# Mixture-of-experts layer, decayed multi-head attention, then the experts layer again

A Trainium2 kernel in Tile, and a series of changes to it. Each change is traced through the code, then its result is given.

Each experts layer splits its tokens into six chunks. For a chunk, `route` normalizes rows into `xn` tiles and computes router logits, `slots` turns them into row numbers, `scatter` writes the rows to the DRAM buffer `xs` by indirect DMA, `experts` runs the gated expert matmuls per 128-row tile, and `combine` gathers and adds the results. `weave` interleaves `experts(c)` with `scatter(c + 1)`, `combine(c - 1)` and the routing of chunk `c + 2`, each at its own pace. The `InOrder` wrappers keep each engine's wrapped instructions in program order, a manual edge puts every scatter behind `self.gp.last`, and Tile supplies slots and semaphores. Attention runs between the two layers, and a guard on the weights selects a general version that overwrites its result when needed.

## The inputs

The reference program's inputs, by name, type and shape:

~~~text
L0_attn_x: float32 [16, 1024, 256]
L0_attn_W_q: float32 [256, 256]
L0_attn_W_k: float32 [256, 256]
L0_attn_W_v: float32 [256, 256]
L0_attn_W_o: float32 [256, 256]
L0_attn_W_down_kv: float32 [256, 64]
L0_attn_W_up_k: float32 [64, 256]
L0_attn_W_up_v: float32 [64, 256]
L0_ffn_router_w: float32 [256, 8]
L0_ffn_router_b: float32 [8]
L0_ffn_we_gate: float32 [8, 256, 256]
L0_ffn_we_up: float32 [8, 256, 256]
L0_ffn_we_down: float32 [8, 256, 256]
~~~

## The kernel

This version passes the check below. Parts that the changes do not touch are left out, as marked.

~~~python
from collections import deque
from contextlib import ExitStack
import numpy as np
import concourse.bass as bass
import concourse.tile as tile
from concourse import mybir
from concourse.bass import IndirectOffsetOnAxis, ds
F32 = mybir.dt.float32
F32R = mybir.dt.float32r
I32 = mybir.dt.int32
AF = mybir.ActivationFunctionType
ALU = mybir.AluOpType
AX = mybir.AxisListType
PSUM = bass.MemoryType.PSUM
DRAM = bass.MemoryType.DRAM
PE = mybir.EngineType.PE
NO_SYNC = mybir.DependencyInfo(mybir.DependencyClass.NoSync, mybir.DependencyReason.DATA)
P = 128
D = 256
E = 8
S = 1024
H = 16
HD = 16
LAM = 0.01
EPS = 1e-5
VW = HD + 1
def constants():
    k = np.arange(P)
    nt = ntiles(max(CHUNKS))
    ti = np.broadcast_to(np.arange(nt, dtype=np.float32)[None, :, None], (1, nt, E)).reshape(1, nt * E)
    i = np.arange(S, dtype=np.float64) - S // 2
    tab = np.stack([np.exp(LAM * i), np.exp(-LAM * i)])
    dd = np.exp(-2 * LAM * np.maximum(k[:, None] - k[None, :], 0))
    c = np.arange(2 * S - P)
    return {
        "c_ident": np.eye(P, dtype=np.float32),
        "c_tri": (k[:, None] < k[None, :]).astype(np.float32),
        "c_ti": np.ascontiguousarray(ti),
        "c_decay": tab.astype(np.float32),
        "c_diag": dd.astype(np.float32),
        "c_toep": (np.exp(-LAM * np.abs(k[:, None] - (c[None, :] - (S - P)))) / 16).astype(np.float32),
        "c_blk": (k[:, None] // HD == k[None, :] // HD).astype(np.float32),
    }
class InOrder:
    def __init__(self, tc, eng):
        self.tc, self.eng, self.last = tc, eng, None
    def __getattr__(self, nm):
        f = getattr(self.eng, nm)
        def g(*a, **k):
            r = f(*a, **k)
            self.tc.keep_in_program_order(r)
            self.last = r.ins
            return r
        return g
def ntiles(ct):
    return (2 * ct) // P + E - 1
class Moe:
    def __init__(self, tc, ctx, ins, chunks, tag, xs, ys):
        self.tc, self.nc, self.ins, self.chunks, self.tag = tc, tc.nc, ins, chunks, tag
        self.xs, self.ys = xs, ys
        self.info = {}
        nc = tc.nc
        self.pe, self.ve, self.ac, self.gp = (InOrder(tc, e) for e in (nc.tensor, nc.vector, nc.scalar, nc.gpsimd))
        mk = lambda n, b, **k: ctx.enter_context(tc.tile_pool(name=n + tag, bufs=b, **k))
        self.cp = mk("cp", 1)
        self.px = mk("px", 5)
        self.pn = mk("pn", 10)
        self.pr = mk("pr", 2)
        self.p3 = mk("p3", 3)
        self.p4 = mk("p4", 4)
        self.pc = mk("pc", 2)
        self.ps_t = mk("ps_t", 3, space=PSUM)
        self.ps_g = mk("ps_g", 2, space=PSUM)
        self.ps_y = mk("ps_y", 1, space=PSUM)
        self.ps_r = mk("ps_r", 2, space=PSUM)
        cp = self.cp
        t = tag
        self.ident = cp.tile([P, P], F32, name="ident" + t)
        nc.sync.dma_start(self.ident, ins["c_ident"])
        self.tri = cp.tile([P, P], F32, name="tri" + t)
        nc.sync.dma_start(self.tri, ins["c_tri"])
        self.ones = cp.tile([P, P], F32, name="ones" + t)
        nc.vector.memset(self.ones, 1.0)
        self.rw = cp.tile([P, 2, E], F32, name="rw" + t)
        nc.sync.dma_start(self.rw, ins["L0_ffn_router_w"].rearrange("(k p) e -> p k e", p=P))
        self.rb = cp.tile([P, E], F32, name="rb" + t)
        nc.sync.dma_start(self.rb, ins["L0_ffn_router_b"].unsqueeze(0).to_broadcast([P, E]))
        nt = ins["c_ti"].shape[1] // E
        self.ti = cp.tile([1, nt, E], F32, name="ti" + t)
        nc.sync.dma_start(self.ti.rearrange("p n e -> p (n e)"), ins["c_ti"])
        self.desc = cp.tile([P, E], F32, name="desc" + t)
        for e in range(E):
            nc.vector.memset(self.desc[:, e : e + 1], float(E - e))
        self.mhalf = cp.tile([P, 4], F32, name="mhalf" + t)
        nc.vector.memset(self.mhalf, -0.5)
        self.W1 = cp.tile([P, E, 2, 2, 512], F32R, name="W1" + t)
        self.W2 = cp.tile([P, E, 2, 2, D], F32R, name="W2" + t)
    def load_weights(self):
        nc = self.nc
        ins = self.ins
        W1f = self.W1.rearrange("p e h k n -> p (e h k n)")
        W2f = self.W2.rearrange("p e h k n -> p (e h k n)")
        self.W1f, self.W2f = W1f, W2f
        for e in range(E):
            wa = self.pn.tile([P, 4, D], F32, name="xn" + self.tag)
            for j, nm in enumerate(("L0_ffn_we_gate", "L0_ffn_we_up")):
                nc.scalar.dma_start(
                    wa.rearrange("p (k j) n -> p k j n", j=2)[:, :, j, :], ins[nm][e].rearrange("(k p) n -> p k n", p=P)
                )
            wb = self.pn.tile([P, 4, D], F32, name="xn" + self.tag)
            nc.scalar.dma_start(wb[:, 0:2], ins["L0_ffn_we_down"][e].rearrange("(k p) n -> p k n", p=P))
            for src, dst in (
                (wa.rearrange("p (k j) n -> p k (j n)", j=2), self.W1[:, e]),
                (wb[:, 0:2], self.W2[:, e]),
            ):
                self.ac.activation(dst[:, 0], src, AF.Copy)
                self.ve.tensor_tensor(dst[:, 1], src, dst[:, 0].bitcast(F32), ALU.subtract)
            yield
    def n_route(self, c):
        return self.chunks[c][1] // 256 + 8
    def routed(self, c, xin):
        yield from self.route(c, xin)
        yield from self.slots(c)
    def n_routed(self, c):
        return self.n_route(c) + 14
    def n_scatter(self, c):
        return self.chunks[c][1] // 128
    def n_combine(self, c):
        return self.chunks[c][1] // 128 + 4
    def route(self, c, xin):
        nc = self.nc
        c0, ct = self.chunks[c]
        G = ct // P
        t = self.tag
        MG = max(n for _, n in self.chunks) // P
        lg = self.pr.tile([P, MG, E], F32, name="lg" + t)[:, :G]
        xts, xns, mvs, rss, xTs = {}, [], {}, {}, {}
        def load(u):
            r0 = c0 + (u // 2) * 512
            xts[u] = self.px.tile([P, 2, D], F32, name="xt" + t)
            nc.sync.dma_start(xts[u], xin[r0 : r0 + 512, :].rearrange("(p a) d -> p a d", a=4)[:, (u % 2) * 2 : (u % 2) * 2 + 2])
        def stats(u):
            st = self.p3.tile([P, 2, 6], F32, name="st" + t)
            mv = self.p4.tile([P, 2, 2], F32, name="mv" + t)
            for a in range(2):
                self.ve.bn_stats(st[:, a], xts[u][:, a])
                self.ve.bn_aggr(mv[:, a], st[:, a])
            ve = self.p4.tile([P, 2], F32, name="ve" + t)
            self.ve.tensor_scalar(ve, mv[:, :, 1], EPS, None, ALU.add)
            rs = self.p4.tile([P, 2], F32, name="rs" + t)
            self.gp.tensor_tensor(rs, ve, self.mhalf[:, :2], ALU.pow)
            mvs[u], rss[u] = mv, rs
        def norm(u):
            if u % 2 == 0:
                xns.append(self.pn.tile([P, 4, D], F32, name="xn" + t))
            mv, rs = mvs.pop(u), rss.pop(u)
            for a in range(2):
                self.ve.tensor_scalar(
                    xns[-1][:, (u % 2) * 2 + a], xts[u][:, a], mv[:, a, 0:1], rs[:, a : a + 1], ALU.subtract, ALU.mult
                )
        def trans(u):
            tp = self.ps_t.tile([P, 4, P], F32, name="tp" + t)
            for a in range(2):
                for k in range(2):
                    self.pe.transpose(tp[:, a * 2 + k], xns[u // 2][:, (u % 2) * 2 + a, k * P : k * P + P], self.ident)
            xTs[u] = self.p3.tile([P, 4, P], F32, name="xT" + t, bufs=3)
            self.ac.activation(xTs[u], tp, AF.Copy)
        def logits(u):
            xT = xTs.pop(u)
            lp = self.ps_r.tile([P, 2, E], F32, name="lp" + t, tag="rr" + t)
            for a in range(2):
                for k in range(2):
                    self.pe.matmul(lp[:, a], xT[:, a * 2 + k], self.rw[:, k], start=(k == 0), stop=(k == 1), skip_group_check=True)
            self.ve.tensor_tensor(lg[:, u * 2 : u * 2 + 2], lp, self.rb.unsqueeze(1).to_broadcast([P, 2, E]), ALU.add)
        self.info[c] = (lg, xns)
        yield from pipe(ct // 256, [(load, 0), (stats, 2), (norm, 4), (trans, 5), (logits, 7)])
    def slots(self, c):
        nc, tc = self.nc, self.tc
        ct = self.chunks[c][1]
        G = ct // P
        NT = ntiles(ct)
        t = self.tag
        pr = self.pr
        MG = max(n for _, n in self.chunks) // P
        MNT = ntiles(max(n for _, n in self.chunks))
        lg, xns = self.info[c]
        V = self.ve
        f3 = lambda nm, tag=None: pr.tile([P, MG, E], F32, name=nm + t, tag=(tag or nm) + t, bufs=1)[:, :G]
        f2 = lambda nm, dt=F32, b=1: pr.tile([P, MG], dt, name=nm + t, bufs=b)[:, :G]
        f1 = lambda nm, dt=F32: pr.tile([P, E], dt, name=nm + t, bufs=1)
# ... lines 191 to 225 left out
        pre = self.ps_r.tile([P, MG, E], F32, name="pre" + t, tag="rr" + t)[:, :G]
        self.pe.matmul(pre, self.tri, ohs, start=True, stop=True)
        cnt = self.ps_r.tile([P, MG, E], F32, name="cnt" + t, tag="rr" + t)[:, :G]
# ... lines 229 to 253 left out
        for j, s in enumerate((1, 2, 4)):
            a, b = ca[j], ca[j + 1]
            V.tensor_copy(b[:, :s], a[:, :s])
            V.tensor_tensor(b[:, s:], a[:, s:], a[:, : E - s], ALU.add)
        end = ca[3]
        base = f1("base")
        V.tensor_tensor(base, end, tl, ALU.subtract)
        V.tensor_scalar(base, base, float(P), None, ALU.mult)
        V.tensor_tensor(pos, pos, bg(base), ALU.add)
        yield
        sl = []
        for j in range(2):
            pj = f3("pj", "eq")
            V.tensor_tensor(pj, oh[j], pos, ALU.mult)
            sf = f2("sf")
            V.tensor_reduce(sf, pj, AX.X, ALU.add)
            si = f2(f"slot{j}", I32, 4)
            V.tensor_copy(si, sf)
            sl.append(si)
            yield
        cmp = pr.tile([1, MNT, E], F32, name="cmp" + t, bufs=1)[:, :NT]
        V.tensor_tensor(cmp, self.ti[:, :NT], end[0:1].unsqueeze(1).to_broadcast([1, NT, E]), ALU.is_ge)
        ef = pr.tile([1, MNT], F32, name="ef" + t, bufs=1)[:, :NT]
        V.tensor_reduce(ef, cmp, AX.X, ALU.add)
        ei = pr.tile([1, MNT, 2], I32, name="ei" + t, bufs=3)[:, :NT]
        V.tensor_scalar(ei[:, :, 0], ef, float(E - 1), 2048.0, ALU.min, ALU.mult)
        V.tensor_scalar(ei[:, :, 1], ef, float(E - 1), 1024.0, ALU.min, ALU.mult)
        yield
        self.info[c] = (sl, w1, w2, ei, xns)
    def scatter(self, c):
        nc, tc = self.nc, self.tc
        ct = self.chunks[c][1]
        sl, xns = self.info[c][0], self.info[c][4]
        xs = self.xs[c % 2]
        grp = f"sc{self.tag}{c}"
        first = True
        for g in range(ct // 512):
            for a in range(4):
                for j in range(2):
                    col = g * 4 + a
                    r = nc.gpsimd.indirect_dma_start(
                        out=xs[0 : ntiles(ct) * P, :],
                        out_offset=IndirectOffsetOnAxis(ap=sl[j][:, col : col + 1], axis=0),
                        in_=xns[g][:, a, :],
                        in_offset=None,
                    )
                    if self.gp.last is not None:
                        tc.add_manual_dep(r.ins, self.gp.last.name, NO_SYNC, reason="program order")
                    if not first:
                        tc.declare_no_dep(r.ins, group=grp, reason="slots are distinct")
                    tc.add_to_no_dep_group(grp, r.ins)
                    first = False
                yield
    def experts(self, c):
        nc = self.nc
        t = self.tag
        _, ct = self.chunks[c]
        NT = ntiles(ct)
        ei = self.info[c][3]
# ... lines 313 to 315 left out
        def load(i):
            n = min(2, NT - i)
            x = self.p3.tile([P, 2, D], F32, name="xe" + t, bufs=2)
            nc.sync.dma_start(x[:, :n], xs[i * P : (i + n) * P, :].rearrange("(a p) d -> p a d", p=P))
            for j in range(n):
                xl[i + j] = x[:, j]
        def split(src, nm):
            hi = self.p3.tile([P, 2, P], F32R, name=nm + "h" + t, bufs=3 if nm == "h" else 2)
            lo = self.p3.tile([P, 2, P], F32R, name=nm + "l" + t, bufs=3 if nm == "h" else 2)
            self.ac.activation(hi, src, AF.Copy)
            self.ve.tensor_tensor(lo, src, hi.bitcast(F32), ALU.subtract)
            return hi, lo
        def tpx(i):
            tp = self.ps_t.tile([P, 4, P], F32, name="tp" + t)[:, :2]
            x = xl.pop(i)
            for k in range(2):
                self.pe.transpose(tp[:, k], x[:, k * P : k * P + P], self.ident)
            st[i] = [split(tp, "x")]
        def mm(ps, hl, wf, off, n):
            hi, lo = hl
            seq = [(hi, 0, 0), (hi, 0, 1), (hi, 1, 0), (hi, 1, 1), (lo, 0, 0), (lo, 0, 1)]
            for q, (s, w, k) in enumerate(seq):
                self.pe.matmul(
                    ps, s[:, k], wf[:, ds(off + (w * 2 + k) * n, n)], start=(q == 0), stop=(q == 5)
                )
        def gu(i):
            o1 = regs[i, 0]
            ps = self.ps_g.tile([P, 512], F32, name="gu" + t)
            mm(ps, st[i][0], self.W1f, o1, 512)
            sg = self.p3.tile([P, D], F32, name="sg" + t)
            self.ac.activation(sg, ps[:, :D], AF.Silu)
            self.ve.tensor_tensor(sg, ps[:, D:], sg, ALU.mult)
            st[i].append(sg)
        def tph(i):
            tp = self.ps_t.tile([P, 4, P], F32, name="tp" + t)[:, :2]
            for k in range(2):
                self.pe.transpose(tp[:, k], st[i][1][:, k * P : k * P + P], self.ident)
            st[i].append(split(tp, "h"))
        def dn(i):
            o2 = regs[i, 1]
            ps = self.ps_y.tile([P, D], F32, name="yp" + t)
            mm(ps, st[i][2], self.W2f, o2, D)
            y = self.p3.tile([P, D], F32, name="y" + t)
            self.ac.activation(y, ps, AF.Copy)
            nc.sync.dma_start(ys[i * P : (i + 1) * P, :], y)
            del st[i]
# ... lines 362 to 364 left out
        def rl(i):
            for j in range(2):
                regs[i, j] = nc.values_load(
                    ei[0:1, i, j : j + 1], engines=[PE], min_val=0, max_val=7 * (2048, 1024)[j],
                    skip_runtime_bounds_check_because="the expert number is clamped on chip")
        for i in range(-1, NT + 3):
            if i % 2 == 1 and i + 3 < NT:
                load(i + 3)
            if 0 <= i + 1 < NT:
                tpx(i + 1)
                rl(i + 1)
            if 0 <= i - 2 < NT:
                tph(i - 2)
            if 0 <= i < NT:
                gu(i)
            if 0 <= i - 3 < NT:
                dn(i - 3)
            yield
    def combine(self, c, xin, xout):
        nc = self.nc
        t = self.tag
        c0, ct = self.chunks[c]
        sl, w1, w2 = self.info[c][:3]
        ys = self.ys[c % 2]
        xts, yts = {}, {}
        def gather(n):
            if n % 2 == 0:
                r0 = c0 + (n // 4) * 512
                xts[n // 2] = self.pc.tile([P, 2, D], F32, name="xc" + t, bufs=3)
                nc.sync.dma_start(xts[n // 2], xin[r0 : r0 + 512, :].rearrange("(p a) d -> p a d", a=4)[:, n % 4 : n % 4 + 2])
            for j in range(2):
                yts[n, j] = self.pc.tile([P, D], F32, name=f"yt{j}" + t, bufs=5)
                self.gp.indirect_dma_start(
                    out=yts[n, j][:, :], out_offset=None, in_=ys[0 : ntiles(ct) * P, :],
                    in_offset=IndirectOffsetOnAxis(ap=sl[j][:, n : n + 1], axis=0),
                )
        def add(n):
            xt = xts[n // 2]
            for j, w in enumerate((w1, w2)):
                self.ve.scalar_tensor_tensor(xt[:, n % 2], yts.pop((n, j)), w[:, n : n + 1], xt[:, n % 2], ALU.mult, ALU.add)
            if n % 2 == 1:
                r0 = c0 + (n // 4) * 512
                o = xout[r0 : r0 + 512, :].rearrange("(p a) d -> p a d", a=4)
                nc.sync.dma_start(o[:, n % 4 - 1 : n % 4 + 1], xt)
        yield from pipe(ct // P, [(gather, 0), (add, 4)])
def pipe(n, stages):
    for i in range(n + stages[-1][1]):
        for f, lag in reversed(stages):
            if 0 <= i - lag < n:
                f(i - lag)
        yield
def drain(gen):
    for _ in gen:
        pass
def later(f, *a):
    yield from f(*a)
def weave(main, n, others):
    done = [0] * len(others)
    for i, _ in enumerate(main):
        f = (i + 1) / n
        for k, (g, m, a, b) in enumerate(others):
            while done[k] < m * min(1.0, (f - a) / (b - a)):
                done[k] += 1
                next(g, None)
    for g, *_ in others:
        drain(g)
def chain(*gens):
    for g in gens:
        yield from g
def moe(tc, ins, xin, xout, chunks, tag, xs, ys, fresh):
    nc = tc.nc
    with ExitStack() as ctx:
        m = Moe(tc, ctx, ins, chunks, tag, xs, ys)
        n = len(chunks)
        def prefill(k, r0, r1):
            for r in range(r0, r1, 256):
                e = min(256, r1 - r) // P
                nc.sync.dma_start(xs[k][r : r + e * P, :].rearrange("(a p) d -> p a d", p=P), z[:, :e])
        rows = [ntiles(x) * P for _, x in chunks]
        r0 = m.route(0, xin)
        next(r0)
        if fresh:
            z = m.p3.tile([P, 2, D], F32, name="xe" + tag, bufs=2)
            nc.vector.memset(z, 0.0)
            prefill(0, 0, rows[0])
        weave(r0, m.n_route(0), [(m.load_weights(), 8, 0.0, 1.0)])
        drain(m.slots(0))
        weave(m.scatter(0), m.n_scatter(0), [(m.routed(1, xin), m.n_routed(1), 0.0, 1.0)])
        if fresh:
            prefill(1, 0, max(rows[1::2]))
            prefill(0, rows[0], max(rows[0::2]))
        for c in range(n):
            others = []
            if c + 1 < n:
                others.append((m.scatter(c + 1), m.n_scatter(c + 1), 0.0, 0.9))
            if c > 0:
                others.append((m.combine(c - 1, xin, xout), m.n_combine(c - 1), 0.0, 0.93))
            if c + 2 < n:
                others.append((m.route(c + 2, xin), m.n_route(c + 2), 0.0, 0.82))
                others.append((later(m.slots, c + 2), 14, 0.82, 0.97))
            weave(m.experts(c), ntiles(chunks[c][1]) + 4, others)
        drain(m.combine(n - 1, xin, xout))
class Attn:
    def __init__(self, tc, ctx, ins, nb, xin, xout, tag="B"):
        self.tc, self.nc, self.ins, self.nb, self.xin, self.xout = tc, tc.nc, ins, nb, xin, xout
        nc = tc.nc
        self.pe = InOrder(tc, nc.tensor)
        mk = lambda n, b, **k: ctx.enter_context(tc.tile_pool(name=n + tag, bufs=b, **k))
        self.cp = cp = mk("cp", 1)
        self.t1 = mk("t1", 1)
        self.t2 = mk("t2", 2)
        self.pp = mk("pp", 6)
        self.dp = mk("dp", 2, space=DRAM)
        self.ps_s = mk("ps_s", 3, space=PSUM)
        self.ps_o = mk("ps_o", 1, space=PSUM)
        self.ps_m = mk("ps_m", 1, space=PSUM)
        L = lambda n: ins["L0_attn_" + n]
        self.ident = cp.tile([P, P], F32, name="identB")
        nc.sync.dma_start(self.ident, ins["c_ident"])
        self.diag = cp.tile([P, P], F32, name="diagB")
        nc.sync.dma_start(self.diag, ins["c_diag"])
        self.mhalf = cp.tile([P, 2], F32, name="mhalfB")
        nc.vector.memset(self.mhalf, -0.5)
        self.tab = cp.tile([P, 2, S], F32, name="tabB")
        for v in range(2):
            nc.sync.dma_start(self.tab[:, v], ins["c_decay"][1 - v : 2 - v, :].to_broadcast([P, S]))
        def split(dst_h, dst_l, src):
            nc.scalar.activation(dst_h, src, AF.Copy)
            nc.vector.tensor_tensor(dst_l, src, dst_h.bitcast(F32), ALU.subtract)
        def wload(nm, src_ap, shape, scale=None):
            st = self.t1.tile(shape, F32, name="wst", tag="ah")
            nc.sync.dma_start(st, src_ap)
            if scale is not None:
                nc.scalar.mul(st, st, scale)
            hi = cp.tile(shape, F32R, name=nm + "h")
            lo = cp.tile(shape, F32R, name=nm + "l")
            split(hi, lo, st)
            return hi, lo
        r = lambda ap: ap.rearrange("(k p) n -> p k n", p=P)
        self.wq = wload("wq", r(L("W_q")), [P, 2, D], 1.0 / 16)
        self.wo = wload("wo", r(L("W_o")), [P, 2, D])
        self.up = []
        for nm in ("W_up_k", "W_up_v"):
            st = self.t1.tile([P, 2, D], F32, name="wst", tag="ah")[:, 0]
            nc.sync.dma_start(st[0:64], L(nm))
            nc.sync.dma_start(st[64:128], L(nm))
            hi = cp.tile([P, D], F32R, name=nm + "h")
            lo = cp.tile([P, D], F32R, name=nm + "l")
            split(hi, lo, st)
            self.up.append((hi, lo))
        wk = self.t1.tile([P, 2, D], F32, name="wst", tag="ah")
        wv = self.t1.tile([P, 2, D], F32, name="wst2", tag="al")
# ... lines 517 to 519 left out
        wkT = self.t1.tile([P, 2, D], F32, name="wst2", tag="al")
        for m in range(2):
            tp = self.ps_m.tile([P, 512], F32, name="m")
# ... lines 523 to 525 left out
        wd = self.t1.tile([P, 2, 2, 64], F32, name="wd", tag="ah")
        for j in range(2):
            nc.sync.dma_start(wd[:, :, j, :], r(L("W_down_kv")))
        hi = cp.tile([P, 2, P], F32R, name="wlh")
        lo = cp.tile([P, 2, P], F32R, name="wll")
        self.wl = (hi, lo)
        for d in range(2):
            tp = self.ps_m.tile([P, 512], F32, name="m")
# ... lines 534 to 536 left out
        self.V = [cp.tile([P, 8, H, VW], F32, name=f"V{i}") for i in range(2)]
        for v in self.V:
            nc.gpsimd.memset(v[:, :, :, HD : HD + 1], 1.0)
        self.Q = [[cp.tile([P, 2, S], F32R, name=f"Q{i}{a}") for a in range(2)] for i in range(2)]
        self.K = [[cp.tile([P, 2, S], F32R, name=f"K{i}{a}") for a in range(4)] for i in range(2)]
# ... lines 542 to 544 left out
        self.O = self.ps_o.tile([P, 512], F32, name="O")
# ... lines 546 to 548 left out
    def prep(self, b):
        nc, ins = self.nc, self.ins
        dq = self.dp.tile([2, H, HD, 2, S], F32, name="dq")
        dk = self.dp.tile([H, 2, HD, 2, S], F32, name="dk")
        self.st[b] = (dq, dk)
        V = self.V[b % 2]
        mm = self.pe.matmul
        for hf in range(2):
            xT = {}
            xh = self.t1.tile([P, 2, 512], F32R, name="xTh")
            xl = self.t1.tile([P, 2, 512], F32R, name="xTl")
            xs = []
            for t2 in range(2):
                T = hf * 4 + t2 * 2
                x = self.t2.tile([P, 2, D], F32, name="xb")
                r0 = b * S + T * P
                nc.sync.dma_start(x, self.xin[r0 : r0 + 256, :].rearrange("(a p) d -> p a d", p=P))
                stt = self.t2.tile([P, 2, 6], F32, name="stt")
                mv = self.t2.tile([P, 2, 2], F32, name="mv")
# ... lines 568 to 570 left out
                rs = self.t2.tile([P, 2], F32, name="rs")
                nc.vector.tensor_scalar(rs, mv[:, :, 1], EPS, None, ALU.add)
                rs2 = self.t2.tile([P, 2], F32, name="rs2")
# ... lines 574 to 576 left out
            for t2 in range(2):
# ... lines 578 to 580 left out
                tp = self.ps_m.tile([P, 512], F32, name="m").rearrange("p (k a c) -> p k a c", k=2, a=2)
# ... lines 582 to 590 left out
            def rows(ps, dst, m):
                ys = []
                for v in range(2):
                    y = self.t2.tile([P, 512], F32, name="yq")
                    nc.vector.tensor_tensor(y, ps, self.tab[:, v if dst is dq else 1 - v, cols], ALU.mult)
                    ys.append(y)
                for v in range(2):
                    z = self.t2.tile([P, 2, 512], F32R, name="yz")
# ... lines 599 to 607 left out
            for m in range(2):
                ps = self.ps_m.tile([P, 512], F32, name="m")
# ... lines 610 to 617 left out
            ps = self.ps_m.tile([P, 512], F32, name="m")
# ... lines 619 to 622 left out
            lat = self.t1.tile([P, 512], F32R, name="lat")
# ... lines 624 to 626 left out
            for m in range(2):
                ps = self.ps_m.tile([P, 512], F32, name="m")
# ... lines 629 to 633 left out
            for t2 in range(2):
                ps = self.ps_m.tile([P, 512], F32, name="m")
# ... lines 636 to 639 left out
                T = hf * 4 + t2 * 2
                nc.vector.tensor_copy(V[:, T : T + 2, :, 0:HD], ps.rearrange("p (a h c) -> p a h c", a=2, h=H))
                yield
    def load(self, b, g):
        nc = self.nc
        dq, dk = self.st[b]
        i = g % 2
        for rep in range(2):
            for a in range(2):
                h = g * 4 + 2 * a
                nc.sync.dma_start(
                    self.Q[i][a][64 * rep : 64 * rep + 64].bitcast(F32).rearrange("p v s -> p (v s)"),
                    dq[:, h : h + 2].rearrange("l h c v s -> l (h c) (v s)"),
                )
            for a in range(4):
                for l in range(2):
                    o = 64 * rep + 32 * l + 16 * (a % 2)
                    nc.sync.dma_start(self.K[i][a][o : o + 16].bitcast(F32), dk[g * 4 + a, rep])
    def s_unit(self, b, g, hf, T):
# ... lines 659 to 663 left out
        for a in range(2):
            sp = self.ps_s.tile([P, 2, 512], F32, name="s")
# ... lines 666 to 674 left out
            pt = self.pp.tile([P, 2, 512], F32, name="p")
# ... lines 676 to 678 left out
    def av_unit(self, b, g, hf, T, pts):
        nc = self.nc
        V = self.V[b % 2]
        for j in range(4):
            self.pe.matmul(
                self.O[32 * j : 32 * j + VW, :], V[:, T, g * 4 + j, :], pts[j // 2][:, j % 2, :],
                start=(T == 0), stop=(T == 7), skip_group_check=True, tile_position=(0, 32 * j),
            )
    def norm(self, b, g, hf):
        nc = self.nc
        osb = self.t2.tile([P, 512], F32, name="osb")
        nc.vector.tensor_copy(osb, self.O)
        if b not in self.att:
            self.att[b] = self.t1.tile([P, 8, D], F32, name="att")
        att = self.att[b]
        def piece():
            tp = self.ps_m.tile([P, 512], F32, name="m")
            for q in range(4):
                self.pe.transpose(tp[:, q * P : q * P + P], osb[:, q * P : q * P + P], self.ident)
            tv = tp.rearrange("p (q h c) -> p q h c", q=4, h=4)
            rc = self.t2.tile([P, 4, 4], F32, name="rc")
            nc.vector.reciprocal(rc, tv[:, :, :, HD])
            nc.vector.tensor_tensor(
                att[:, hf * 4 : hf * 4 + 4, g * 64 : g * 64 + 64].rearrange("p q (h c) -> p q h c", h=4),
                tv[:, :, :, 0:HD], rc.unsqueeze(3).to_broadcast([P, 4, 4, HD]), ALU.mult,
            )
        return piece
    def finish(self, b):
# ... lines 707 to 709 left out
        for t2 in range(4):
            T = t2 * 2
            tp = self.ps_m.tile([P, 512], F32, name="m")
# ... lines 713 to 715 left out
            ah = self.t1.tile([P, 512], F32R, name="ah", tag="ah")
            al = self.t1.tile([P, 512], F32R, name="al", tag="al")
            nc.vector.tensor_copy(ah, tp)
            nc.vector.tensor_tensor(al, tp, ah.bitcast(F32), ALU.subtract)
            xr = self.t2.tile([P, 2, D], F32, name="xr")
# ... lines 721 to 723 left out
            ps = self.ps_m.tile([P, 512], F32, name="m")
# ... lines 725 to 732 left out
    LAG = 2
    def run(self):
# ... lines 735 to 754 left out
        def av(now):
            b, g, hf, T, pts = pend.popleft()
            self.av_unit(b, g, hf, T, pts)
            if T == 7:
                jobs.append((now + 2, self.norm(b, g, hf)))
                if g == 3 and hf == 1:
                    jobs.append((now + 2, self.finish(b)))
# ... lines 762 to 779 left out
        while step(n + 10):
            pass
def attention(tc, ins, xin, xout, nb):
    with ExitStack() as ctx:
        Attn(tc, ctx, ins, nb, xin, xout).run()
def score_guard(tc, ins, pool):
    nc = tc.nc
    with ExitStack() as c:
        sp = c.enter_context(tc.tile_pool(name="gs", bufs=1))
        pp = c.enter_context(tc.tile_pool(name="gps", bufs=2, space=PSUM))
        L = lambda n: ins["L0_attn_" + n]
        r = lambda ap: ap.rearrange("(k p) n -> p k n", p=P)
        ident = sp.tile([P, P], F32, name="g_id")
        blk = sp.tile([P, P], F32, name="g_blk")
        ones = sp.tile([P, P], F32, name="g_ones")
# ... lines 795 to 798 left out
        for n in ("W_q", "W_k", "W_v"):
            w[n] = sp.tile([P, 2, D], F32, name="g_" + n)
            nc.sync.dma_start(w[n], r(L(n)))
        wd = sp.tile([P, 2, 64], F32, name="g_wd")
        nc.sync.dma_start(wd, r(L("W_down_kv")))
        up = sp.tile([64, 2, D], F32, name="g_up")
# ... lines 805 to 808 left out
        wT = sp.tile([P, 2, D], F32, name="g_wT")
        for m in range(2):
            tp = pp.tile([P, 512], F32, name="gp")
# ... lines 812 to 814 left out
        tp = pp.tile([P, 512], F32, name="gp")
        for m in range(2):
            nc.tensor.matmul(tp[:64, :D], wd[:, m], wT[:, m], start=(m == 0), stop=(m == 1))
        latT = sp.tile([64, D], F32, name="g_latT")
        nc.vector.tensor_copy(latT, tp[:64, :D])
        M = sp.tile([P, 2, 2, D], F32, name="g_M")
        for k in range(2):
            tp = pp.tile([P, 512], F32, name="gp")
            nc.tensor.matmul(tp, latT[:, k * P : k * P + P], up.rearrange("p j n -> p (j n)"), start=True, stop=True)
            nc.vector.tensor_copy(M[:, k].rearrange("p j n -> p (j n)"), tp)
        st = sp.tile([P, 3], F32, name="g_st")
        G = [sp.tile([P, P], F32, name=f"g_G{i}") for i in range(2)]
        for m in range(2):
            ms = slice(m * P, m * P + P)
            for i, a in enumerate((w["W_q"], M[:, :, 0])):
                tp = pp.tile([P, 512], F32, name="gp")
# ... lines 831 to 833 left out
            r1 = sp.tile([P, P], F32, name="g_r1")
            r2 = sp.tile([P, P], F32, name="g_r2")
            for dst, (a, b) in ((r1, (0, 1)), (r2, (1, 0))):
                tp = pp.tile([P, 512], F32, name="gp")
# ... lines 838 to 840 left out
            rs = sp.tile([P, 2], F32, name="g_rs")
            nc.vector.memset(rs, 0.0)
            nc.vector.tensor_reduce(rs[:, 0:1], r1, AX.X, ALU.add)
            tp = pp.tile([P, 512], F32, name="gp")
            nc.tensor.matmul(tp[:, :2], blk, rs, start=True, stop=True)
            nc.vector.tensor_scalar(st[:, m : m + 1], tp[:, 0:1], 250.0, None, ALU.is_le)
        sq = sp.tile([P, 2, D], F32, name="g_sq")
        nc.vector.tensor_tensor(sq, M[:, :, 1], M[:, :, 1], ALU.mult)
        rs = sp.tile([P, 2], F32, name="g_rs")
        nc.vector.memset(rs, 0.0)
        nc.vector.tensor_reduce(rs[:, 0:1], sq.rearrange("p k n -> p (k n)"), AX.X, ALU.add)
        tp = pp.tile([P, 512], F32, name="gp")
        nc.tensor.matmul(tp[:, :2], ones, rs, start=True, stop=True)
        nc.vector.tensor_scalar(st[:, 2:3], tp[:, 0:1], 1.0e10, None, ALU.is_le)
        tp = pp.tile([P, 512], F32, name="gp")
        nc.tensor.matmul(tp[:, :3], ones, st, start=True, stop=True)
        tot = sp.tile([1, 1], F32, name="g_tot")
        nc.vector.tensor_reduce(tot, tp[0:1, :3], AX.X, ALU.add)
        flag = pool.tile([1, 1], I32, name="g_flag")
        nc.vector.tensor_scalar(flag, tot, 3.0 * P - 0.5, None, ALU.is_lt)
    return flag
def general_attention(tc, ins, xin, xout, nb):
    nc = tc.nc
    with ExitStack() as ctx:
        mk = lambda n, b, **k: ctx.enter_context(tc.tile_pool(name=n + "G", bufs=b, **k))
# ... lines 866 to 869 left out
        L = lambda n: ins["L0_attn_" + n]
        r = lambda ap: ap.rearrange("(k p) n -> p k n", p=P)
        def ld(nm, shape, src):
            t = cp.tile(shape, F32, name="G_" + nm)
            nc.sync.dma_start(t, src)
            return t
# ... lines 876 to 881 left out
        mhalf = cp.tile([P, 8], F32, name="G_mh")
        nc.vector.memset(mhalf, -0.5)
        nc.vector.tensor_tensor(wk, wk, wv, ALU.add)
        wT = cp.tile([P, 2, D], F32, name="G_wT")
        for m in range(2):
            tp = ps.tile([P, 512], F32, name="gp")
# ... lines 888 to 890 left out
        wl = cp.tile([P, 2, 64], F32, name="G_wl")
        for d in range(2):
            tp = ps.tile([P, 512], F32, name="gp")
# ... lines 894 to 896 left out
        with tc.For_i(0, nb * S, S) as row:
            x = cp.tile([P, 8, D], F32, name="G_x")
            nc.sync.dma_start(x, xin[ds(row, S), :].rearrange("(t p) d -> p t d", p=P))
            xn = cp.tile([P, 8, D], F32, name="G_xn")
            xnT = cp.tile([P, 2, S], F32, name="G_xnT")
            att = cp.tile([P, 8, D], F32, name="G_att")
            st = cp.tile([P, 8, 6], F32, name="G_st")
            mv = cp.tile([P, 8, 2], F32, name="G_mv")
            ve = cp.tile([P, 8], F32, name="G_ve")
            rs = cp.tile([P, 8], F32, name="G_rs")
# ... lines 907 to 911 left out
            for t in range(8):
                nc.vector.tensor_scalar(xn[:, t], x[:, t], mv[:, t, 0:1], rs[:, t : t + 1], ALU.subtract, ALU.mult)
                tp = ps.tile([P, 512], F32, name="gp")
# ... lines 915 to 917 left out
            lat = cp.tile([64, S], F32, name="G_lat")
            for hf in range(2):
                c = slice(hf * 512, hf * 512 + 512)
                tp = ps.tile([P, 512], F32, name="gp")
# ... lines 922 to 924 left out
            with tc.For_i(0, D, HD) as col:
                wq = t2.tile([P, 2, HD], F32, name="G_wq")
                nc.sync.dma_start(wq, r(L("W_q")[:, ds(col, HD)]))
                uk = t2.tile([64, HD], F32, name="G_uk")
                nc.sync.dma_start(uk, L("W_up_k")[:, ds(col, HD)])
                uv = t2.tile([64, HD], F32, name="G_uv")
                nc.sync.dma_start(uv, L("W_up_v")[:, ds(col, HD)])
                q = t2.tile([HD, S], F32, name="G_q")
                k_ = t2.tile([HD, S], F32, name="G_k")
                v = t2.tile([P, 8, HD], F32, name="G_v")
                o = t2.tile([P, 8, HD], F32, name="G_o")
                for hf in range(2):
                    c = slice(hf * 512, hf * 512 + 512)
                    tp = ps.tile([P, 512], F32, name="gp")
# ... lines 939 to 941 left out
                    tp = ps.tile([P, 512], F32, name="gp")
                    nc.tensor.matmul(tp[:HD], uk, lat[:, c], start=True, stop=True)
                    nc.vector.tensor_copy(k_[:, c], tp[:HD])
                for t in range(8):
                    tp = ps.tile([P, 512], F32, name="gp")
                    nc.tensor.matmul(tp[:, :HD], lat[:, t * P : t * P + P], uv, start=True, stop=True)
                    nc.vector.tensor_copy(v[:, t], tp[:, :HD])
                for t in range(8):
                    sc = t2.tile([P, S], F32, name="G_sc")
                    for hf in range(2):
                        c = slice(hf * 512, hf * 512 + 512)
                        tp = pss.tile([P, 512], F32, name="gs")
# ... lines 954 to 956 left out
                    mx = t2.tile([P, 1], F32, name="G_mx")
                    nc.vector.tensor_reduce(mx, sc, AX.X, ALU.max)
                    nc.vector.tensor_scalar(sc, sc, mx, None, ALU.subtract)
                    nc.scalar.activation(sc, sc, AF.Exp)
                    sm = t2.tile([P, 1], F32, name="G_sm")
                    nc.vector.tensor_reduce(sm, sc, AX.X, ALU.add)
                    rc = t2.tile([P, 1], F32, name="G_rc")
                    nc.vector.reciprocal(rc, sm)
                    pt = t2.tile([P, 8, P], F32, name="G_pt")
                    for j in range(2):
                        tp = pss.tile([P, 512], F32, name="gs")
# ... lines 968 to 970 left out
                    op = ps.tile([P, 512], F32, name="gp")
                    for j in range(8):
                        nc.tensor.matmul(op[:, :HD], pt[:, j], v[:, j], start=(j == 0), stop=(j == 7))
                    nc.vector.tensor_scalar(o[:, t], op[:, :HD], rc, None, ALU.mult)
                nc.vector.tensor_copy(att[:, :, ds(col, HD)], o)
            for t in range(8):
                tp = ps.tile([P, 512], F32, name="gp")
                for k in range(2):
                    nc.tensor.transpose(tp[:, k * P : k * P + P], att[:, t, k * P : k * P + P], ident)
                aT = t2.tile([P, 2, P], F32, name="G_aT")
                nc.vector.tensor_copy(aT.rearrange("p k c -> p (k c)"), tp[:, :D])
                tp = ps.tile([P, 512], F32, name="gp")
                for k in range(2):
                    nc.tensor.matmul(tp[:, :D], aT[:, k], wo[:, k], start=(k == 0), stop=(k == 1))
                nc.vector.tensor_tensor(x[:, t], tp[:, :D], x[:, t], ALU.add)
            nc.sync.dma_start(xout[ds(row, S), :].rearrange("(t p) d -> p t d", p=P), x)
CHUNKS = (1024, 2048, 3584, 3584, 3584, 2560)
def spans(sizes):
    out, o = [], 0
    for n in sizes:
        out.append((o, n))
        o += n
    return out
def build(tc, ins, out):
    nc = tc.nc
    nt, nb = out.shape[0], out.shape[0] // S
    with ExitStack() as ctx:
        dp = ctx.enter_context(tc.tile_pool(name="xd", bufs=1, space=DRAM))
        fp = ctx.enter_context(tc.tile_pool(name="fl", bufs=1))
        x1 = dp.tile([nt, D], F32, name="x1")
        x2 = dp.tile([nt, D], F32, name="x2")
        flag = score_guard(tc, ins, fp)
        R = max(ntiles(c) for c in CHUNKS) * P
        xs = [dp.tile([R, D], F32, name=f"xs{i}") for i in range(2)]
        ys = [dp.tile([R, D], F32, name=f"ys{i}") for i in range(2)]
        moe(tc, ins, ins["L0_attn_x"], x1, spans(CHUNKS), "A", xs, ys, True)
        attention(tc, ins, x1, x2, nb)
        rv = nc.values_load(
            flag[0:1, 0:1], min_val=0, max_val=1, skip_runtime_bounds_check_because="it is the result of a comparison"
        )
        with tc.If(rv != 0):
            general_attention(tc, ins, x1, x2, nb)
        moe(tc, ins, x2, out, spans(CHUNKS), "C", xs, ys, False)
_INS = [
    "L0_attn_x", "L0_attn_W_q", "L0_attn_W_k", "L0_attn_W_v", "L0_attn_W_o", "L0_attn_W_down_kv", "L0_attn_W_up_k",
    "L0_attn_W_up_v", "L0_ffn_router_w", "L0_ffn_router_b", "L0_ffn_we_gate", "L0_ffn_we_up", "L0_ffn_we_down",
]
def kernel(**inputs):
    import concourse.bacc as bacc
    from concourse.bass_utils import run_bass_kernel_spmd
    x = np.ascontiguousarray(inputs["L0_attn_x"])
    arrays = {n: np.ascontiguousarray(inputs[n]) for n in _INS}
# ... lines 1023 to 1025 left out
    ins = {
        n: nc.dram_tensor("in_" + n, a.shape, mybir.dt.from_np(a.dtype), kind="ExternalInput").ap()
        for n, a in arrays.items()
    }
    out = nc.dram_tensor("out_x", arrays["L0_attn_x"].shape, F32, kind="ExternalOutput").ap()
# ... lines 1031 to 1035 left out
~~~

## The check

Each version is built for the chip and then run in the instruction-level simulator with its race detector on. The run must end, and the outputs must be finite and agree with the reference within bounds. A version can fail by a data race (a PSUM bank conflict among them), a semaphore race, a deadlock, NaN or inf, wrong values, a read of memory that it has not written, or a refusal by the build. The simulator fills memory that was never written with NaN and refuses most reads of bytes that still belong to an earlier tile. Tile gives a tile its slot at its first write; tiles of one tag take their slots in the order in which the code first writes them, while other ready work may be reordered; a deadlock over slots is found when the kernel is built.

## Change 1, to the kernel above

~~~diff
--- before.py
+++ after.py
@@ -320,8 +320,8 @@
             for j in range(n):
                 xl[i + j] = x[:, j]
         def split(src, nm):
-            hi = self.p3.tile([P, 2, P], F32R, name=nm + "h" + t, bufs=3 if nm == "h" else 2)
-            lo = self.p3.tile([P, 2, P], F32R, name=nm + "l" + t, bufs=3 if nm == "h" else 2)
+            hi = self.p3.tile([P, 2, P], F32R, name=nm + "h" + t, bufs=2)
+            lo = self.p3.tile([P, 2, P], F32R, name=nm + "l" + t, bufs=2)
             self.ac.activation(hi, src, AF.Copy)
             self.ve.tensor_tensor(lo, src, hi.bitcast(F32), ALU.subtract)
             return hi, lo
@@ -377,8 +377,8 @@
                 tph(i - 2)
             if 0 <= i < NT:
                 gu(i)
-            if 0 <= i - 3 < NT:
-                dn(i - 3)
+            if 0 <= i - 2 < NT:
+                dn(i - 2)
             yield
     def combine(self, c, xin, xout):
         nc = self.nc
~~~

The change gives the `h` split tiles two buffers instead of three and runs `dn` one step earlier, in the same step as the `tph` of its tile. Two things are to be checked: whether each `hh`/`hl` slot is released by an earlier `dn` before `tph` needs it again, and whether the in-order PE, ACT and VE streams can run `tph(i - 2)`, `gu(i)` and `dn(i - 2)` without a cyclic wait.

In step i the code emits `tpx(i + 1)`, `tph(i - 2)`, `gu(i)`, then `dn(i - 2)`. Outside `split`, the only readers of an `hh`/`hl` pair are the matmuls of its tile's `dn`. When `tph(i - 2)` writes a pair, `dn(i - 3)` has been emitted in step i-1 and `dn(i - 4)` in step i-2. Both older pairs have their last reader ahead of the new write, so two slots suffice.

On PE the order is the transposes of `tpx` and `tph`, the `gu(i)` matmuls, the `dn(i - 2)` matmuls. ACT runs the `x` Copy, the `h` Copy, `AF.Silu` and the `y` Copy; VE runs both subtracts and the multiply. The `h` Copy waits for transposes already emitted, `dn` waits for that Copy and its subtract, and `AF.Silu` waits for `gu(i)`, which stands before `dn` on PE. The single `yp` bank is freed by step i-1's `y` Copy, and `sg` of tile i-2 is read before `gu(i)` takes a third slot. Each of these waits points backward in emission order, so they form no cycle.

The range still gives `NT + 4` yields, and step `NT + 2` computes nothing.

Verdict: it passes the check.

Result: the version passed the check.

## Change 2, on top of change 1

~~~diff
--- before.py
+++ after.py
@@ -64,7 +64,7 @@
         mk = lambda n, b, **k: ctx.enter_context(tc.tile_pool(name=n + tag, bufs=b, **k))
         self.cp = mk("cp", 1)
         self.px = mk("px", 5)
-        self.pn = mk("pn", 10)
+        self.pn = mk("pn", 9)
         self.pr = mk("pr", 2)
         self.p3 = mk("p3", 3)
         self.p4 = mk("p4", 4)
@@ -126,7 +126,7 @@
     def n_scatter(self, c):
         return self.chunks[c][1] // 128
     def n_combine(self, c):
-        return self.chunks[c][1] // 128 + 4
+        return self.chunks[c][1] // 128 + 5
     def route(self, c, xin):
         nc = self.nc
         c0, ct = self.chunks[c]
@@ -367,7 +367,7 @@
                 regs[i, j] = nc.values_load(
                     ei[0:1, i, j : j + 1], engines=[PE], min_val=0, max_val=7 * (2048, 1024)[j],
                     skip_runtime_bounds_check_because="the expert number is clamped on chip")
-        for i in range(-1, NT + 3):
+        for i in range(-1, NT + 2):
             if i % 2 == 1 and i + 3 < NT:
                 load(i + 3)
             if 0 <= i + 1 < NT:
@@ -390,10 +390,10 @@
         def gather(n):
             if n % 2 == 0:
                 r0 = c0 + (n // 4) * 512
-                xts[n // 2] = self.pc.tile([P, 2, D], F32, name="xc" + t, bufs=3)
+                xts[n // 2] = self.pc.tile([P, 2, D], F32, name="xc" + t, bufs=4)
                 nc.sync.dma_start(xts[n // 2], xin[r0 : r0 + 512, :].rearrange("(p a) d -> p a d", a=4)[:, n % 4 : n % 4 + 2])
             for j in range(2):
-                yts[n, j] = self.pc.tile([P, D], F32, name=f"yt{j}" + t, bufs=5)
+                yts[n, j] = self.pc.tile([P, D], F32, name=f"yt{j}" + t, bufs=6)
                 self.gp.indirect_dma_start(
                     out=yts[n, j][:, :], out_offset=None, in_=ys[0 : ntiles(ct) * P, :],
                     in_offset=IndirectOffsetOnAxis(ap=sl[j][:, n : n + 1], axis=0),
@@ -406,7 +406,7 @@
                 r0 = c0 + (n // 4) * 512
                 o = xout[r0 : r0 + 512, :].rearrange("(p a) d -> p a d", a=4)
                 nc.sync.dma_start(o[:, n % 4 - 1 : n % 4 + 1], xt)
-        yield from pipe(ct // P, [(gather, 0), (add, 4)])
+        yield from pipe(ct // P, [(gather, 0), (add, 5)])
 def pipe(n, stages):
     for i in range(n + stages[-1][1]):
         for f, lag in reversed(stages):
@@ -416,8 +416,6 @@
 def drain(gen):
     for _ in gen:
         pass
-def later(f, *a):
-    yield from f(*a)
 def weave(main, n, others):
     done = [0] * len(others)
     for i, _ in enumerate(main):
@@ -437,14 +435,14 @@
         m = Moe(tc, ctx, ins, chunks, tag, xs, ys)
         n = len(chunks)
         def prefill(k, r0, r1):
-            for r in range(r0, r1, 256):
-                e = min(256, r1 - r) // P
+            for r in range(r0, r1, 512):
+                e = min(512, r1 - r) // P
                 nc.sync.dma_start(xs[k][r : r + e * P, :].rearrange("(a p) d -> p a d", p=P), z[:, :e])
         rows = [ntiles(x) * P for _, x in chunks]
         r0 = m.route(0, xin)
         next(r0)
         if fresh:
-            z = m.p3.tile([P, 2, D], F32, name="xe" + tag, bufs=2)
+            z = m.pn.tile([P, 4, D], F32, name="xn" + tag)
             nc.vector.memset(z, 0.0)
             prefill(0, 0, rows[0])
         weave(r0, m.n_route(0), [(m.load_weights(), 8, 0.0, 1.0)])
@@ -456,13 +454,12 @@
         for c in range(n):
             others = []
             if c + 1 < n:
-                others.append((m.scatter(c + 1), m.n_scatter(c + 1), 0.0, 0.9))
+                others.append((m.scatter(c + 1), m.n_scatter(c + 1), 0.0, 0.93))
             if c > 0:
                 others.append((m.combine(c - 1, xin, xout), m.n_combine(c - 1), 0.0, 0.93))
             if c + 2 < n:
-                others.append((m.route(c + 2, xin), m.n_route(c + 2), 0.0, 0.82))
-                others.append((later(m.slots, c + 2), 14, 0.82, 0.97))
-            weave(m.experts(c), ntiles(chunks[c][1]) + 4, others)
+                others.append((m.routed(c + 2, xin), m.n_routed(c + 2), 0.05, 0.95))
+            weave(m.experts(c), ntiles(chunks[c][1]) + 3, others)
         drain(m.combine(n - 1, xin, xout))
 class Attn:
     def __init__(self, tc, ctx, ins, nb, xin, xout, tag="B"):
@@ -984,7 +981,7 @@
                     nc.tensor.matmul(tp[:, :D], aT[:, k], wo[:, k], start=(k == 0), stop=(k == 1))
                 nc.vector.tensor_tensor(x[:, t], tp[:, :D], x[:, t], ALU.add)
             nc.sync.dma_start(xout[ds(row, S), :].rearrange("(t p) d -> p t d", p=P), x)
-CHUNKS = (1024, 2048, 3584, 3584, 3584, 2560)
+CHUNKS = (1024, 2048, 4096, 4096, 3072, 2048)
 def spans(sizes):
     out, o = [], 0
     for n in sizes:
~~~

The change enlarges the biggest chunks to 4096, cuts `pn` to nine buffers, moves `z` into `xn`, deepens `combine` by one step, and weaves `routed` in place of `route` and `slots`. Two things are to be checked: whether each `xn` tile `norm` writes gets a slot from scatters not ordered behind that write, and whether `z` keeps its `xn` slot through the late `prefill` calls without stalling other `xn` writes.

Chunks 2 and 3 now fill eight `xn` tiles each. `experts(1)` has 39 + 3 = 42 steps, `n_scatter(2)` is 32 and `n_routed(3)` is 38. In step 13, `scatter(2)` reaches ceil(32·(13/42)/0.93) = 11 calls. Four calls release a tile, so two are free and six are held. Then `routed(3)` makes call 11: `norm(6)` asks for chunk 3's fourth tile while three are held. 6 + 3 = 9, so no slot is left.

The next slot needs scatter call 12, the last column of chunk 2's third tile. After `norm(6)` the same pipe step emits `stats(8)`, whose VE instructions stand behind `norm(6)` in program order and feed the `ALU.pow` on `self.gp`. Call 12 comes in step 14, and `tc.add_manual_dep(r.ins, self.gp.last.name, NO_SYNC, reason="program order")` puts it behind that pow. So `norm(6)` waits for call 12, call 12 for the pow, the pow for `stats(8)`, and `stats(8)` for `norm(6)`: a deadlock.

`z` is harmless: its last `prefill` precedes the loop over c, `load_weights` reads its own `xn` tiles within the call that loads them, and chunks 0 and 1 add only six tiles beside it.

Verdict: it deadlocks.

Result: the version deadlocked.

~~~text
DeadlockException: Deadlock detected!
Tile xcA_4921 (needed by I-4922, InstDMACopy from kernel.py::394) is waiting for a slot of tag 'xcA' (without tag= or offset=, a tile's tag is its name) of pool 'pcA' (bufs=4); all of that tag's slots are held by xcA_2502, xcA_2791, xcA_3225, xcA_3689.
Tile yt0A_3691 (needed by I-3694, InstDMACopy from kernel.py::50) is waiting for a slot of tag 'yt0A' (without tag= or offset=, a tile's tag is its name) of pool 'pcA' (bufs=6); all of that tag's slots are held by yt0A_2504, yt0A_2621, yt0A_2793, yt0A_2999, yt0A_3227, yt0A_3460.
Tile yt1A_3695 (needed by I-3698, InstDMACopy from kernel.py::50) is waiting for a slot of tag 'yt1A' (without tag= or offset=, a tile's tag is its name) of pool 'pcA' (bufs=6); all of that tag's slots are held by yt1A_2508, yt1A_2625, yt1A_2797, yt1A_3003, yt1A_3231, yt1A_3464.
[cut]
~~~

## Change 3, on top of change 1

~~~diff
--- before.py
+++ after.py
@@ -64,7 +64,7 @@
         mk = lambda n, b, **k: ctx.enter_context(tc.tile_pool(name=n + tag, bufs=b, **k))
         self.cp = mk("cp", 1)
         self.px = mk("px", 5)
-        self.pn = mk("pn", 10)
+        self.pn = mk("pn", 9)
         self.pr = mk("pr", 2)
         self.p3 = mk("p3", 3)
         self.p4 = mk("p4", 4)
@@ -367,7 +367,7 @@
                 regs[i, j] = nc.values_load(
                     ei[0:1, i, j : j + 1], engines=[PE], min_val=0, max_val=7 * (2048, 1024)[j],
                     skip_runtime_bounds_check_because="the expert number is clamped on chip")
-        for i in range(-1, NT + 3):
+        for i in range(-1, NT + 2):
             if i % 2 == 1 and i + 3 < NT:
                 load(i + 3)
             if 0 <= i + 1 < NT:
@@ -390,7 +390,7 @@
         def gather(n):
             if n % 2 == 0:
                 r0 = c0 + (n // 4) * 512
-                xts[n // 2] = self.pc.tile([P, 2, D], F32, name="xc" + t, bufs=3)
+                xts[n // 2] = self.pc.tile([P, 2, D], F32, name="xc" + t, bufs=4)
                 nc.sync.dma_start(xts[n // 2], xin[r0 : r0 + 512, :].rearrange("(p a) d -> p a d", a=4)[:, n % 4 : n % 4 + 2])
             for j in range(2):
                 yts[n, j] = self.pc.tile([P, D], F32, name=f"yt{j}" + t, bufs=5)
@@ -416,8 +416,6 @@
 def drain(gen):
     for _ in gen:
         pass
-def later(f, *a):
-    yield from f(*a)
 def weave(main, n, others):
     done = [0] * len(others)
     for i, _ in enumerate(main):
@@ -456,13 +454,12 @@
         for c in range(n):
             others = []
             if c + 1 < n:
-                others.append((m.scatter(c + 1), m.n_scatter(c + 1), 0.0, 0.9))
+                others.append((m.scatter(c + 1), m.n_scatter(c + 1), 0.0, 0.93))
             if c > 0:
                 others.append((m.combine(c - 1, xin, xout), m.n_combine(c - 1), 0.0, 0.93))
             if c + 2 < n:
-                others.append((m.route(c + 2, xin), m.n_route(c + 2), 0.0, 0.82))
-                others.append((later(m.slots, c + 2), 14, 0.82, 0.97))
-            weave(m.experts(c), ntiles(chunks[c][1]) + 4, others)
+                others.append((m.routed(c + 2, xin), m.n_routed(c + 2), 0.05, 0.95))
+            weave(m.experts(c), ntiles(chunks[c][1]) + 3, others)
         drain(m.combine(n - 1, xin, xout))
 class Attn:
     def __init__(self, tc, ctx, ins, nb, xin, xout, tag="B"):
~~~

The change cuts `pn` to nine buffers, gives `xc` four, shortens the `experts` loop by one step, paces `scatter` to 0.93, and weaves `routed` from 0.05 to 0.95. Two things are to be checked: whether each `xn` tile `norm` writes gets one of nine slots from scatters that program order does not place behind it, and whether the loop to `NT + 2` still runs `dn` for every tile.

Chunks 2 and 3 hold 3584 rows, seven `xn` tiles each. `experts(1)` has 42 steps, `n_scatter(2)` is 28 and `n_routed(3)` is 14 + 8 + 14 = 36. In step 15 the scatters reach ceil(28·(15/42)/0.93) = 11 calls. A tile takes four calls, so two of chunk 2's tiles are free and five held. `routed(3)` then makes call 13, where `norm(8)` wants chunk 3's fifth tile with four held: 5 + 4 fills all nine slots.

Scatter call 12 would complete the third tile, but it is emitted in step 16. Between them, `stats(10)` follows `norm(8)` in the same pipe step; its VE work is in order behind `norm(8)`, and its `ALU.pow` becomes `self.gp.last`. The manual edge in `scatter` places call 12 behind that pow. The circle is `norm(8)` → slot → call 12 → pow → `stats(10)` → `norm(8)`, and nothing in it can start.

The shorter loop is sound: its last i is `NT + 1`, which runs `tph` and `dn` for tile `NT - 1`, and the `NT + 3` yields match `weave`.

Verdict: it deadlocks.

Result: the version deadlocked.

~~~text
DeadlockException: Deadlock detected!
Tile xcA_4815 (needed by I-4816, InstDMACopy from kernel.py::394) is waiting for a slot of tag 'xcA' (without tag= or offset=, a tile's tag is its name) of pool 'pcA' (bufs=4); all of that tag's slots are held by xcA_2475, xcA_2764, xcA_3268, xcA_3710.
Tile yt0A_3712 (needed by I-3715, InstDMACopy from kernel.py::50) is waiting for a slot of tag 'yt0A' (without tag= or offset=, a tile's tag is its name) of pool 'pcA' (bufs=5); all of that tag's slots are held by yt0A_2588, yt0A_2766, yt0A_2966, yt0A_3270, yt0A_3499.
Tile yt1A_3716 (needed by I-3719, InstDMACopy from kernel.py::50) is waiting for a slot of tag 'yt1A' (without tag= or offset=, a tile's tag is its name) of pool 'pcA' (bufs=5); all of that tag's slots are held by yt1A_2592, yt1A_2770, yt1A_2970, yt1A_3274, yt1A_3503.
[cut]
~~~

## Change 4, on top of change 1

~~~diff
--- before.py
+++ after.py
@@ -367,7 +367,7 @@
                 regs[i, j] = nc.values_load(
                     ei[0:1, i, j : j + 1], engines=[PE], min_val=0, max_val=7 * (2048, 1024)[j],
                     skip_runtime_bounds_check_because="the expert number is clamped on chip")
-        for i in range(-1, NT + 3):
+        for i in range(-1, NT + 2):
             if i % 2 == 1 and i + 3 < NT:
                 load(i + 3)
             if 0 <= i + 1 < NT:
@@ -460,9 +460,8 @@
             if c > 0:
                 others.append((m.combine(c - 1, xin, xout), m.n_combine(c - 1), 0.0, 0.93))
             if c + 2 < n:
-                others.append((m.route(c + 2, xin), m.n_route(c + 2), 0.0, 0.82))
-                others.append((later(m.slots, c + 2), 14, 0.82, 0.97))
-            weave(m.experts(c), ntiles(chunks[c][1]) + 4, others)
+                others.append((m.routed(c + 2, xin), m.n_routed(c + 2), 0.05, 0.95))
+            weave(m.experts(c), ntiles(chunks[c][1]) + 3, others)
         drain(m.combine(n - 1, xin, xout))
 class Attn:
     def __init__(self, tc, ctx, ins, nb, xin, xout, tag="B"):
@@ -984,7 +983,7 @@
                     nc.tensor.matmul(tp[:, :D], aT[:, k], wo[:, k], start=(k == 0), stop=(k == 1))
                 nc.vector.tensor_tensor(x[:, t], tp[:, :D], x[:, t], ALU.add)
             nc.sync.dma_start(xout[ds(row, S), :].rearrange("(t p) d -> p t d", p=P), x)
-CHUNKS = (1024, 2048, 3584, 3584, 3584, 2560)
+CHUNKS = (1024, 2048, 4096, 4096, 3072, 2048)
 def spans(sizes):
     out, o = [], 0
     for n in sizes:
~~~

The change sets chunk sizes up to 4096, shortens the `experts` loop by one step, and weaves `routed` from 0.05 to 0.95 in place of separate `route` and `slots`. Two things are to be checked: whether ten `xn` slots suffice when `norm` fills eight groups while `scatter` still holds groups of the previous chunk, and whether tiles sized from `MG` and `MNT` still fit SBUF and their PSUM banks.

A chunk of 4096 fills eight `xn` tiles. In the 42 steps of `experts(1)`, `scatter(2)` has 32 calls paced to 0.9 and `routed(3)` has 38 paced from 0.05 to 0.95. In step 17 the scatters reach ceil(32·(17/42)/0.9) = 15 calls. At four calls per tile three tiles are free, and five of chunk 2 remain. `routed(3)` then makes call 15: `norm(10)` wants chunk 3's sixth tile while five are held. 5 + 5 occupies all ten slots.

Scatter call 16 would free the next tile, but it comes in step 18. By then `stats(12)`, emitted right after `norm(10)` and behind it on in-order VE, has made its `ALU.pow` the new `self.gp.last`. The edge in `scatter` holds call 16 behind that pow. `norm(10)` waits for call 16, which waits for the pow, which waits for `stats(12)`, which waits for `norm(10)`: a deadlock.

At the second place, `MG` is 32, so `pre` and `cnt` take 1 KiB of a 2 KiB PSUM bank, and an `f3` tile grows by 128 bytes per partition. Neither enters the circle.

Verdict: it deadlocks.

Result: the version deadlocked.

~~~text
DeadlockException: Deadlock detected!
Tile xtA_3681 (needed by I-3682, InstDMACopy from kernel.py::141) is waiting for a slot of tag 'xtA' (without tag= or offset=, a tile's tag is its name) of pool 'pxA' (bufs=5); all of that tag's slots are held by xtA_3293, xtA_3372, xtA_3448, xtA_3521, xtA_3608.
Tile xnA_3595 (needed by I-3596, InstTensorScalarPtr from kernel.py::50) is waiting for a slot of tag 'xnA' (without tag= or offset=, a tile's tag is its name) of pool 'pnA' (bufs=10); all of that tag's slots are held by xnA_1427, xnA_1530, xnA_1625, xnA_1774, xnA_1867, xnA_2837, xnA_2974, xnA_3131, xnA_3280, xnA_3435.
[cut]
~~~

## Change 5, on top of change 1

~~~diff
--- before.py
+++ after.py
@@ -64,7 +64,7 @@
         mk = lambda n, b, **k: ctx.enter_context(tc.tile_pool(name=n + tag, bufs=b, **k))
         self.cp = mk("cp", 1)
         self.px = mk("px", 5)
-        self.pn = mk("pn", 10)
+        self.pn = mk("pn", 9)
         self.pr = mk("pr", 2)
         self.p3 = mk("p3", 3)
         self.p4 = mk("p4", 4)
@@ -367,7 +367,7 @@
                 regs[i, j] = nc.values_load(
                     ei[0:1, i, j : j + 1], engines=[PE], min_val=0, max_val=7 * (2048, 1024)[j],
                     skip_runtime_bounds_check_because="the expert number is clamped on chip")
-        for i in range(-1, NT + 3):
+        for i in range(-1, NT + 2):
             if i % 2 == 1 and i + 3 < NT:
                 load(i + 3)
             if 0 <= i + 1 < NT:
@@ -390,7 +390,7 @@
         def gather(n):
             if n % 2 == 0:
                 r0 = c0 + (n // 4) * 512
-                xts[n // 2] = self.pc.tile([P, 2, D], F32, name="xc" + t, bufs=3)
+                xts[n // 2] = self.pc.tile([P, 2, D], F32, name="xc" + t, bufs=4)
                 nc.sync.dma_start(xts[n // 2], xin[r0 : r0 + 512, :].rearrange("(p a) d -> p a d", a=4)[:, n % 4 : n % 4 + 2])
             for j in range(2):
                 yts[n, j] = self.pc.tile([P, D], F32, name=f"yt{j}" + t, bufs=5)
@@ -416,8 +416,6 @@
 def drain(gen):
     for _ in gen:
         pass
-def later(f, *a):
-    yield from f(*a)
 def weave(main, n, others):
     done = [0] * len(others)
     for i, _ in enumerate(main):
@@ -460,9 +458,8 @@
             if c > 0:
                 others.append((m.combine(c - 1, xin, xout), m.n_combine(c - 1), 0.0, 0.93))
             if c + 2 < n:
-                others.append((m.route(c + 2, xin), m.n_route(c + 2), 0.0, 0.82))
-                others.append((later(m.slots, c + 2), 14, 0.82, 0.97))
-            weave(m.experts(c), ntiles(chunks[c][1]) + 4, others)
+                others.append((m.routed(c + 2, xin), m.n_routed(c + 2), 0.05, 0.95))
+            weave(m.experts(c), ntiles(chunks[c][1]) + 3, others)
         drain(m.combine(n - 1, xin, xout))
 class Attn:
     def __init__(self, tc, ctx, ins, nb, xin, xout, tag="B"):
~~~

The change cuts `pn` to nine buffers, gives `xc` four, shortens the `experts` loop by one step, and weaves `routed` from 0.05 to 0.95 while `scatter` keeps its 0.9 pace. Two things are to be checked: whether each `xn` slot `norm` waits for is freed by scatters that do not follow, through `self.gp.last`, work behind that `norm`, and whether the loop to `NT + 2` reaches the last `dn`.

`experts(1)` has 42 steps. Beside it, `scatter(2)` has 28 calls paced to 0.9, four for each of chunk 2's seven `xn` tiles, and `routed(3)` has 36 calls. In step 17 the scatters reach ceil(28·(17/42)/0.9) = 13, so three tiles are free and four held. `routed(3)` then makes call 15, in which `norm(10)` first writes chunk 3's sixth tile while five are held. 4 + 5 uses all nine slots.

The fourth tile of chunk 2 still needs calls 14, 15 and 16, and call 14 comes only in step 18. In the pipe step of `norm(10)`, `stats(12)` is emitted after it, so its `bn_stats` and `ve` instructions queue behind `norm(10)` on VE. They feed the `ALU.pow` that is `self.gp.last` when call 14 is emitted, and later `self.gp` work follows that pow in order. All three calls stand behind it through the manual edge. `norm(10)` waits for scatters, they for the pow, the pow for `stats(12)`, and that for `norm(10)`: the circle is closed.

The loop itself is complete: i = `NT + 1` runs `dn(NT - 1)`.

Verdict: it deadlocks.

Result: the version deadlocked.

~~~text
DeadlockException: Deadlock detected!
Tile xtA_4978 (needed by I-4979, InstDMACopy from kernel.py::141) is waiting for a slot of tag 'xtA' (without tag= or offset=, a tile's tag is its name) of pool 'pxA' (bufs=5); all of that tag's slots are held by xtA_3218, xtA_3303, xtA_3379, xtA_3446, xtA_4928.
Tile xnA_3520 (needed by I-3521, InstTensorScalarPtr from kernel.py::50) is waiting for a slot of tag 'xnA' (without tag= or offset=, a tile's tag is its name) of pool 'pnA' (bufs=9); all of that tag's slots are held by xnA_1419, xnA_1562, xnA_1665, xnA_1762, xnA_2774, xnA_2905, xnA_3062, xnA_3205, xnA_3366.
Tile xeA_3735 (needed by I-3736, InstDMACopy from kernel.py::319) is waiting for a slot of tag 'xeA' (without tag= or offset=, a tile's tag is its name) of pool 'p3A' (bufs=2); all of that tag's slots are held by xeA_3448, xeA_3604.
[cut]
~~~
